# A change to a kernel

A Trainium2 kernel in raw Bass for eight cores. Each change is traced through the code before it is run; then its result is given, and at the end why.

## The inputs

From the reference program:

~~~python
kernel_name = 'mk_seq_postln_d1_jaxref_2048_784d1f'
def setup_inputs(seed: int = 0):
    np.random.seed(seed)
    _w = jnp.asarray
    def _L0_attn_setup():
        import jax, jax.numpy as jnp
        import numpy as np
        NUM_HEADS = 16
        HEAD_DIM = 128
        key = jax.random.key(seed)
        x = jax.random.normal(key, (2, 2048, 2048), dtype=jnp.float32)
        return {'x': x}
    _L0_attn_in = _L0_attn_setup()
    def _L0_ffn_setup():
        import jax, jax.numpy as jnp
        import numpy as np
        from jax import lax
        H = 2048
        I = 1408
        E = 16
        TOP_K = 6
        IS = 2 * I
        def _swiglu(x, w13_, w2_):
            gu = x @ w13_.T
            g, u = jnp.split(gu, 2, axis=-1)
            return jax.nn.silu(g) * u @ w2_.T
        key = jax.random.key(seed)
        ks = jax.random.split(key, 6)
        return {'hidden_states': jax.random.normal(ks[0], (1, 2048, H), jnp.float32), 'gate_w': jax.random.normal(ks[1], (E, H), jnp.float32) * 0.02, 'w13': jax.random.normal(ks[2], (E, 2 * I, H), jnp.float32) * 0.02, 'w2': jax.random.normal(ks[3], (E, H, I), jnp.float32) * 0.02, 'sw13': jax.random.normal(ks[4], (2 * IS, H), jnp.float32) * 0.02, 'sw2': jax.random.normal(ks[5], (H, IS), jnp.float32) * 0.02}
    _L0_ffn_in = _L0_ffn_setup()
    _d = {
        "L0_attn_x": _L0_attn_in["x"],
        "L0_ffn_gate_w": _L0_ffn_in["gate_w"],
        "L0_ffn_w13": _L0_ffn_in["w13"],
        "L0_ffn_w2": _L0_ffn_in["w2"],
        "L0_ffn_sw13": _L0_ffn_in["sw13"],
        "L0_ffn_sw2": _L0_ffn_in["sw2"],
    }
    _x0 = _d["L0_attn_x"]
    _d["L0_attn_x"] = jax.random.normal(jax.random.fold_in(jax.random.key(seed), 1), (4, 2048, 2048), dtype=_x0.dtype)
    del _x0
    return _d
~~~

## The kernel

This version passes the check below. Parts that the changes do not touch are left out, as marked.

~~~python
import numpy as np
import ml_dtypes
import concourse.bass as bass
import concourse.mybir as mybir
from concourse import bacc
from concourse.bass_utils import run_bass_kernel_spmd
F32 = mybir.dt.float32
BF16 = mybir.dt.bfloat16
I32 = mybir.dt.int32
I16 = mybir.dt.int16
U32 = mybir.dt.uint32
U8 = mybir.dt.uint8
AF = mybir.ActivationFunctionType
ALU = mybir.AluOpType
AX = mybir.AxisListType
B = 4
L = 2048
H = 2048
NH = 16
NT = 8
NE = 16
IC = 11
SCALE = 1.0 / float(np.sqrt(128.0))
CBIG = 1.0e30
CAP = 1024
TORD = [0, 4, 1, 5, 2, 6, 3, 7]
N_LIST = [16, 14, 12, 10, 8, 6, 4, 2]
SEQ = [0, 7, 1, 6, 2, 5, 3, 4]
STEPS = 8 * NH
LAG = 6
VW = 130
JORD = [x for i in range(11) for x in (i, 11 + i)]
SJORD = [x for i in range(22) for x in (i, 22 + i)]
def build_program(nc):
    d_xmy = nc.dram_tensor("xmy", [1024, H], F32, kind="ExternalInput").ap()
    d_xv = nc.dram_tensor("xv", [NH, 128, L], F32, kind="ExternalInput").ap()
    d_xk = nc.dram_tensor("xk", [NH, 128, L], F32, kind="ExternalInput").ap()
    d_w13 = nc.dram_tensor("w13t", [NE, 11, 128, 4096], F32, kind="ExternalInput").ap()
    d_sw13 = nc.dram_tensor("sw13t", [22, 128, 4096], F32, kind="ExternalInput").ap()
    d_w2 = nc.dram_tensor("w2t", [NE, 4, 128, IC * 512], F32, kind="ExternalInput").ap()
    d_sw2 = nc.dram_tensor("sw2t", [8, 128, IC * 512], F32, kind="ExternalInput").ap()
    d_gw = nc.dram_tensor("gwt", [16, 128, 16], F32, kind="ExternalInput").ap()
    d_id = nc.dram_tensor("identb", [128, 128], BF16, kind="ExternalInput").ap()
    d_mask = nc.dram_tensor("maskb", [128, 256], BF16, kind="ExternalInput").ap()
    d_one = nc.dram_tensor("onesb", [128, 128], BF16, kind="ExternalInput").ap()
    d_lts = nc.dram_tensor("ltsm", [128, 128], BF16, kind="ExternalInput").ap()
    d_gcon = nc.dram_tensor("gcon", [128, 48], F32, kind="ExternalInput").ap()
    d_tokid = nc.dram_tensor("tokid", [128, 8], I32, kind="ExternalInput").ap()
    d_out = nc.dram_tensor("out", [1024, H], F32, kind="ExternalOutput").ap()
    d_x1 = nc.dram_tensor("x1rows", [1024, H], BF16, kind="Internal").ap()
    d_list = nc.dram_tensor("toklist", [128 * 128, 1], I32, kind="Internal").ap()
    d_ybase = nc.dram_tensor("ybase", [128, NE * 32], F32, kind="ExternalInput").ap()
    d_y = nc.dram_tensor("yrows", [2 * CAP, H], BF16, kind="Internal").ap()
    d_yaddr = nc.dram_tensor("yaddr", [1, NE * 32], I32, kind="Internal").ap()
    y_bytes = d_y.bitcast(U8).rearrange("r c -> (r c)")
    from contextlib import ExitStack
    with ExitStack() as ctx:
        def sb(name, cols, dt):
            return ctx.enter_context(nc.sbuf_tensor(name, [128, cols], dt))
        def sem(name):
            return ctx.enter_context(nc.semaphore(name))
        stream = sb("stream", NT * H, F32)
        xt = sb("xt", NT * H, BF16)
        arena = sb("arena", 25600, BF16)
# ... lines 65 to 79 left out
        ps_big = ctx.enter_context(nc.psum_tensor("pb_big", [128, 2048], F32))
        ps_small = ctx.enter_context(nc.psum_tensor("pb_small", [128, 1024], F32))
        pbth = [ctx.enter_context(nc.psum_tensor(f"pbt{i}", [128, 1024], BF16)) for i in "AB"]
# ... lines 83 to 101 left out
        s_pvev = sem("s_pvev")
# ... lines 103 to 107 left out
        s_cast = sem("s_cast")
# ... lines 109 to 116 left out
        s_filled = sem("s_filled")
        s_ids = sem("s_ids")
        s_list = sem("s_list")
        s_xr = [sem(f"s_xr{i}") for i in range(4)]
        s_tr = [sem("s_tr0"), sem("s_tr1")]
        s_trev = [sem("s_trev0"), sem("s_trev1")]
        s_m1g = sem("s_m1g")
        s_m1u = sem("s_m1u")
        s_silu = sem("s_silu")
        s_mul = sem("s_mul")
        s_m2 = sem("s_m2")
        s_m2ev = [sem("s_m2ev0"), sem("s_m2ev1")]
        s_y = [sem(f"s_y{i}") for i in range(8)]
        s_cb = [sem(f"s_cb{i}") for i in range(3)]
        s_cbz = sem("s_cbz")
        s_addr = sem("s_addr")
        s_yz = sem("s_yz")
        s_addrd = sem("s_addrd")
        s_comb = sem("s_comb")
        def ar(off, n):
            return arena[:, off:off + n]
        VB = [xt[:, 2080 * i:2080 * i + 16 * VW] for i in range(3)]
        KTB = [ar(15360 + 2048 * i, 2048) for i in range(2)]
        KIN = [wbufs[i][:].bitcast(F32) for i in range(2)]
        VIN = [wbufs[2 + i][:].bitcast(F32) for i in range(2)]
        IDT, ONE = idb[:], oneb[:]
        def units(i):
            ncols = N_LIST[SEQ[i % 8]] * 128
            return [(0, 1024), (1024, ncols)] if i % 2 == 0 else [(0, ncols)]
        def unit_no(i, u):
            return 3 * (i // 2) + (u if i % 2 == 0 else 2)
        def s_psum(i):
            return ps_big if i % 2 == 0 else ps_small
        def p_buf(i):
            r = i // 2 % 3
            return xt[:, 6240 + 2048 * r:8288 + 2048 * r] if i % 2 == 0 else xt[:, 12384 + 1024 * r:13408 + 1024 * r]
        def pt_buf(i):
            r = i // 2 % 5
            return ar(2048 * r, 2048) if i % 2 == 0 else ar(10240 + 1024 * r, 1024)
        def pt_use(i):
            return 16 * (i // 10 + 1)
        def o_psum(i):
            return pbth[i % 2][:].bitcast(F32)
        def junk(n):
            return ar(16384, H) if n == 0 else ar(0, H)
        XR0, CB0, H0 = 0, 8192, 14336
        ZERO = ar(H0 + 10080, 512)
        GWS = ar(H0 + 11008, 256)
        def scratch(off, cols):
            return ar(H0 + 4096 + 2 * off, 2 * cols).bitcast(F32)
        def st_tile(tt):
            return stream[:, tt * H:(tt + 1) * H]
        def x1r(tt):
            return ar(tt * H, H)
        def xrow(t):
            return ar(XR0 + (t % 4) * H, H)
        def yslot(i):
            return ar(CB0 + i * 512, 512)
        def cbuf(t):
            return ar(CB0 + (t % 3) * H, H)
        def hcol(k, half):
            return ar(H0 + k * 1024 + half * 512, 512)
        def m1_no(e, k):
            return 22 + e * 11 + k
        def m2_bank(n):
            return pbs[n % 6][:, 0:512]
        def turn_after(g, i):
            return 3 * g + i if i < 3 and 3 * g + i < 8 else None
        def m2_no(e, g, i):
            return 64 + e * 32 + g * 8 + i
        def xr_use(e, t):
            return 2 * e + t // 4 + 1
        def cb_use(e, t):
            return (8 * e + t) // 3 + 1
        def cslot(e, t):
            return (8 * e + t) % 3
        with nc.Block() as block:
            @block.sync
            def _(E):
                def load_k(h):
                    if h >= 2:
                        E.wait_ge(s_kcast, h - 1)
                    E.dma_start(out=KIN[h % 2], in_=d_xk[h]).then_inc(s_kin[h % 2], 16)
                def load_v(h):
                    if h >= 2:
                        E.wait_ge(s_vcast, h - 1)
                    E.dma_start(out=VIN[h % 2], in_=d_xv[h]).then_inc(s_vin[h % 2], 16)
                load_k(0)
                load_v(0)
                load_k(1)
                load_v(1)
                for i in range(STEPS):
                    h, idx = divmod(i, 8)
                    ncols = N_LIST[SEQ[idx]] * 128
                    if idx == 0 and h + 2 < NH:
                        load_k(h + 2)
                    elif idx == 4 and h + 2 < NH:
                        load_v(h + 2)
                    E.wait_ge(s_exp, unit_no(i, 1) + 1)
                    if i >= 10:
                        E.wait_ge(s_pv, i - 9)
                    E.dma_start_transpose(out=pt_buf(i)[:, 0:ncols].rearrange("p (k r) -> p k r", r=128),
                                          in_=p_buf(i)[:, 0:ncols]).then_inc(s_pt[i % 10], 16)
                    if h == 0:
                        tt = SEQ[idx]
                        E.dma_start(out=st_tile(tt), in_=d_xmy[tt * 128:(tt + 1) * 128, :]).then_inc(s_xin[tt], 16)
                E.wait_ge(s_fill, 1)
                E.dma_start(out=d_list.rearrange("(p c) o -> p (c o)", p=128), in_=tlist[:]
                            ).then_inc(s_filled, 16)
                for idx, tt in enumerate(SEQ):
                    E.wait_ge(s_cast, idx + 1)
                    E.dma_start_transpose(
                        out=xt[:].rearrange("p (hc t) -> p hc t", hc=16)[:, :, tt * 128:(tt + 1) * 128],
                        in_=x1r(tt)).then_inc(s_xt, 16)
                for tt in SEQ:
                    E.dma_start(out=d_x1[tt * 128:(tt + 1) * 128, :], in_=x1r(tt)).then_inc(s_x1, 16)
                for a in range(2 * CAP // 128):
                    E.dma_start(out=d_y[a * 128:(a + 1) * 128, :].rearrange("p (k c) -> p k c", c=512),
                                in_=ZERO.unsqueeze(1).to_broadcast([128, 4, 512])).then_inc(s_yz, 16)
                E.wait_ge(s_addr, 1)
                E.dma_start(out=d_yaddr, in_=scratch(1280, 512)[0:1, :].bitcast(I32)).then_inc(s_addrd, 16)
                E.wait_ge(s_ids, 16 * 48)
                E.dma_start(out=tlist[:], in_=d_list.rearrange("(p c) o -> p (c o)", p=128)
                            ).then_inc(s_list, 16)
                E.wait_ge(s_addrd, 16)
                for e in range(NE):
                    if e > 1:
                        E.wait_ge(s_comb, 8 * (e - 1))
                    for g in range(4):
                        n0 = e * 32 + g * 8
                        regs = [E.alloc_register(f"yaddr{n0 + i}") for i in range(8)]
                        E.load(regs, d_yaddr[0:1, n0:n0 + 8])
                        at = [E.snap(r, donate=True) for r in regs]
                        for i in range(8):
                            n = m2_no(e, g, i)
                            rows = y_bytes[bass.ds(at[i], 128 * 2 * H)].rearrange("(p c) -> p c", p=128)
                            E.wait_ge(s_m2ev[n % 2], n // 2 + 1)
                            E.dma_start(out=rows[:, 0:1024], in_=yslot(i).bitcast(U8),
                                        bounds_check="skip_entire_dma").then_inc(s_y[i], 16)
                        for r in regs:
                            E.free_register(r)
                for idx, tt in enumerate(SEQ):
                    E.wait_ge(s_ln, NT + idx + 1)
                    E.dma_start(out=d_out[tt * 128:(tt + 1) * 128, :], in_=st_tile(tt)
# ... lines 261 to 263 left out
            def _(E):
                def cast_k(h):
                    E.wait_ge(s_kin[h % 2], 16 * (h // 2 + 1))
                    if h >= 2:
                        E.wait_ge(s_qk, 12 * (h - 1))
                    E.tensor_copy(KTB[h % 2], KIN[h % 2]).then_inc(s_kcast, 1)
                def cast_v(h):
                    E.wait_ge(s_vin[h % 2], 16 * (h // 2 + 1))
                    if h >= 3:
                        E.wait_ge(s_pv, 8 * (h - 2))
                    E.tensor_copy(VB[h % 3].rearrange("p (kt d) -> p kt d", d=VW)[:, :, 0:128],
                                  VIN[h % 2].rearrange("p (kt d) -> p kt d", d=128)).then_inc(s_vcast, 1)
                def load_w13(j):
                    if j >= 22 + NE * 11:
                        return
                    if j >= 4:
                        E.wait_ge(s_m1u, j - 3)
                    src = d_sw13[j] if j < 22 else d_w13[(j - 22) // 11, (j - 22) % 11]
                    E.dma_start(out=wbufs[j % 4][:], in_=src).then_inc(s_w13[j % 4], 16)
                def load_w2(wj):
                    if wj >= 8 + NE * 4:
                        return
                    if wj >= 2:
                        E.wait_ge(s_m2, 8 * (wj - 1))
                    src = d_sw2[wj] if wj < 8 else d_w2[(wj - 8) // 4, (wj - 8) % 4]
                    E.dma_start(out=wsbufs[wj % 2][:], in_=src).then_inc(s_w2[wj % 2], 16)
                def fetch_rows(e, t):
                    if e >= NE:
                        return
                    if t >= 4:
                        E.wait_ge(s_tr[1], 8 * e + t - 3)
                    elif e > 0:
                        E.wait_ge(s_tr[1], 8 * e + t - 3)
                    E.indirect_dma_start(
                        out=xrow(t), out_offset=None, in_=d_x1,
                        in_offset=bass.IndirectOffsetOnAxis(
                            ap=tlist[:, e * 8 + t:e * 8 + t + 1].bitcast(U32), axis=0),
                        bounds_check=last_row, oob_is_err=False).then_inc(s_xr[t % 4], 16)
                def fetch_y(e, t):
# ... lines 303 to 309 left out
                    E.indirect_dma_start(
                        out=ar(CB0 + cslot(e, t) * H, H), out_offset=None, in_=d_y,
                        in_offset=bass.IndirectOffsetOnAxis(
                            ap=cidx[:, t * 16 + e:t * 16 + e + 1].bitcast(U32), axis=0),
                        bounds_check=last_y, oob_is_err=False).then_inc(s_cb[cslot(e, t)], 16)
                last_row, last_y, last_id = (E.alloc_register(n) for n in ("last_row", "last_y", "last_id"))
                E.reg_mov(last_row, 1023)
                E.reg_mov(last_y, 2 * CAP - 1)
                E.reg_mov(last_id, 128 * 128 - 1)
                for h in range(NH):
                    cast_k(h)
                    cast_v(h)
                    if h == 1:
                        E.dma_start(out=GWS.rearrange("p (a b) -> p a b", b=16),
                                    in_=d_gw.rearrange("a p b -> p a b")).then_inc(s_gw, 16)
                E.wait_ge(s_kcast, NH)
                E.wait_ge(s_vcast, NH)
                E.wait_ge(s_pv, STEPS)
                for j in range(2):
                    load_w13(j)
# ... lines 330 to 337 left out
                        E.wait_ge(s_idx, 1)
                        E.wait_ge(s_filled, 16)
                    if j >= 3:
                        for n in range(6 * (j - 3), 6 * (j - 2)):
                            tt, r = divmod(n, 6)
                            E.indirect_dma_start(
                                out=d_list, out_offset=bass.IndirectOffsetOnAxis(
                                    ap=ridx[:, n:n + 1].bitcast(U32), axis=0),
                                in_=tokid[:, tt:tt + 1], in_offset=None,
                                bounds_check=last_id, oob_is_err=False).then_inc(s_ids, 16)
                for wj in range(4):
                    load_w2(wj + 2)
                for j in range(11, 22):
                    load_w13(j + 4)
                    if j == 13:
                        E.wait_ge(s_list, 16)
                        E.wait_ge(s_x1, 16 * NT)
                        for t in range(4):
                            fetch_rows(0, t)
                for wj in range(4, 8):
                    if wj < 6:
                        for t in ((4, 5, 6), (7,))[wj - 4]:
                            fetch_rows(0, t)
                    load_w2(wj + 2)
                E.wait_ge(s_cbz, 1)
                for e in range(NE):
                    for k in range(11):
                        load_w13(m1_no(e, k) + 4)
                        if k == 1:
                            for t in range(3):
                                fetch_y(e - 1, t)
                        elif 4 <= k <= 8:
                            fetch_y(e - 1, k - 1)
                        if k in (2, 3, 9, 10):
                            fetch_rows(e + 1, {2: 0, 3: 1, 9: 2, 10: 3}[k])
# ... lines 373 to 380 left out
            def _(E):
                def scores(i):
                    h, idx = divmod(i, 8)
                    ncols = N_LIST[SEQ[idx]] * 128
                    for u, (lo, hi) in enumerate(units(i)):
                        n = unit_no(i, u)
                        if n >= 3:
                            E.wait_ge(s_exp, n - 2)
                        last = hi == ncols
                        for c in range(lo, hi, 512):
                            w = min(512, hi - c)
                            ins = E.matmul(s_psum(i)[:, c:c + w], KTB[h % 2][:, ncols - 128:ncols],
                                           KTB[h % 2][:, c:c + w], start=True, stop=not (last and c + w == hi))
                        if last:
                            ins = E.matmul(s_psum(i)[:, ncols - 256:ncols], IDT, maskb[:], start=False, stop=True)
                        ins.then_inc(s_qk, 1)
                def values(i):
                    h, idx = divmod(i, 8)
                    N = N_LIST[SEQ[idx]]
                    E.wait_ge(s_pt[i % 10], pt_use(i))
                    if i >= 2:
                        E.wait_ge(s_pvev, i - 1)
                    for kt in range(N):
                        ins = E.matmul(o_psum(i)[:, 0:129], pt_buf(i)[:, kt * 128:(kt + 1) * 128],
                                       VB[h % 3][:, kt * VW:kt * VW + 129],
                                       start=(kt == 0), stop=(kt == N - 1))
                    ins.then_inc(s_pv, 1)
                E.wait_ge(s_const, 32)
                E.wait_ge(s_fill, 1)
                for i in range(STEPS + LAG):
                    if i < STEPS:
                        h = i // 8
                        if i % 8 == 0:
                            E.wait_ge(s_kcast, h + 1)
                        scores(i)
                    if i >= LAG:
                        h = (i - LAG) // 8
                        if (i - LAG) % 8 == 0:
                            E.wait_ge(s_vcast, h + 1)
                        values(i - LAG)
                E.wait_ge(s_constc, 16 * 5)
                E.wait_ge(s_gw, 16)
                E.wait_ge(s_xt, 16 * NT)
                for hc in range(16):
                    for tt in range(NT):
                        ins = E.matmul(pb4[:, tt * 16:(tt + 1) * 16],
                                       xt[:, hc * 1024 + tt * 128: hc * 1024 + (tt + 1) * 128],
                                       GWS[:, hc * 16:(hc + 1) * 16],
                                       start=(hc == 0 and tt == 0), stop=(hc == 15 and tt == NT - 1),
                                       skip_group_check=True)
                ins.then_inc(s_gmm, 1)
                def positions():
                    mask = ar(H0 + 10752, 128)
                    E.wait_ge(s_msk, 1)
                    E.matmul(pb5[:, 0:128], ltsb[:], mask, start=True, stop=False, skip_group_check=True)
                    for t in range(NT):
                        for t2 in range(t + 1, NT):
                            E.matmul(pb5[:, t2 * 16:(t2 + 1) * 16], ONE, mask[:, t * 16:(t + 1) * 16],
                                     start=False, stop=False, skip_group_check=True)
                    for t in range(NT):
                        ins = E.matmul(pb5[:, 128:144], ONE, mask[:, t * 16:(t + 1) * 16],
                                       start=False, stop=(t == NT - 1), skip_group_check=True)
                    ins.then_inc(s_pos, 1)
                def m1(j, widths):
                    wbuf = wbufs[j % 4]
                    E.wait_ge(s_w13[j % 4], 16 * (j // 4 + 1))
                    for part, (free, done) in enumerate(((s_silu, s_m1g), (s_mul, s_m1u))):
                        if j > 0:
                            E.wait_ge(free, j)
                        for hc in range(16):
                            for half in range(2):
                                dst = pbs[2 * part + half][:, 0:512]
                                rhs = xt[:, hc * 1024 + half * 512: hc * 1024 + (half + 1) * 512]
                                if widths is not None:
                                    dst = dst.shape_from_register(widths[half])
                                    rhs = rhs.shape_from_register(widths[half])
# ... lines 457 to 459 left out
                def m2(n, wj, t, width):
                    if n >= 6:
                        E.wait_ge(s_m2ev[n % 2], n // 2 - 2)
                    dst = m2_bank(n)
                    if width is not None:
                        dst = dst.shape_from_register(width)
                    for ici in range(IC):
                        rhs = wsbufs[wj % 2][:, ici * 512:(ici + 1) * 512]
                        if width is not None:
                            rhs = rhs.shape_from_register(width)
                        ins = E.matmul(dst, ar(H0 + ici * 1024 + t * 128, 128), rhs,
                                       start=(ici == 0), stop=(ici == IC - 1), skip_group_check=True)
                    ins.then_inc(s_m2, 1)
                def turn_rows(e, t):
                    if e >= NE:
                        return
                    E.wait_ge(s_xr[t % 4], 16 * xr_use(e, t))
                    for b in range(2):
                        if 8 * e + t > 0:
                            E.wait_ge(s_trev[b], 8 * e + t)
                        for q in range(8):
                            hc = 8 * b + q
                            ins = E.transpose(pbth[b][:, q * 128:(q + 1) * 128],
                                              xrow(t)[:, hc * 128:(hc + 1) * 128], IDT)
                        ins.then_inc(s_tr[b], 1)
                def shared_m2(ihalf):
                    E.wait_ge(s_mul, 11 * (ihalf + 1))
                    if ihalf == 0:
                        E.wait_ge(s_idx, 1)
                    for wj in range(4 * ihalf, 4 * ihalf + 4):
                        E.wait_ge(s_w2[wj % 2], 16 * (wj // 2 + 1))
                        for tt in range(NT):
                            m2(wj * 8 + tt, wj, tt, None)
                            if wj >= 4 and turn_after(wj - 4, tt) is not None:
                                turn_rows(0, turn_after(wj - 4, tt))
                    for b in range(2):
                        E.wait_ge(s_m2ev[b], 16 * (ihalf + 1))
# ... lines 497 to 508 left out
                for e in range(NE):
# ... lines 510 to 514 left out
                    for b in range(2):
                        E.wait_ge(s_trev[b], 8 * (e + 1))
                    for k in range(11):
                        m1(m1_no(e, k), mine[0:2])
                    E.wait_ge(s_mul, m1_no(e, 11))
                    for g in range(4):
                        wj = 8 + e * 4 + g
                        E.wait_ge(s_w2[wj % 2], 16 * (wj // 2 + 1))
                        for i, t in enumerate(TORD):
                            m2(m2_no(e, g, i), wj, t, mine[2 + i])
                            if turn_after(g, i) is not None:
                                turn_rows(e + 1, turn_after(g, i))
                    for b in range(2):
                        E.wait_ge(s_m2ev[b], 32 + 16 * (e + 1))
            @block.vector
            def _(E):
                E.memset(tlist[:], 4095)
                E.memset(ZERO, 0.0)
                for i in range(3):
                    E.memset(VB[i].rearrange("p (kt d) -> p kt d", d=VW)[:, :, 128:130], 1.0)
                E.drain().then_inc(s_fill, 1)
                def peak(i):
                    for u, (lo, hi) in enumerate(units(i)):
                        E.wait_ge(s_qk, unit_no(i, u) + 1)
                        c = i % 8 + 16 * u
                        E.reduce_max(stv[:, c:c + 1], s_psum(i)[:, lo:hi], axis=AX.X, negate=True)
                def shift(i):
                    dst, first = stv[:, 8 + i % 8:9 + i % 8], stv[:, i % 8:i % 8 + 1]
                    if i % 2 == 0:
                        ins = E.tensor_scalar(dst, first, stv[:, 16 + i % 8:17 + i % 8], SCALE,
                                              op0=ALU.min, op1=ALU.mult)
                    else:
                        ins = E.tensor_scalar(dst, first, SCALE, None, op0=ALU.mult)
                    ins.then_inc(s_max, 1)
                def total(j):
                    E.wait_ge(s_pv, j + 1)
                    E.reciprocal(stv[:, 24 + j % 8:25 + j % 8], o_psum(j)[:, 128:129])
                def add_out(j):
                    h, idx = divmod(j, 8)
                    s = SEQ[idx]
                    if h == 0:
                        E.wait_ge(s_xin[s], 16)
                    dst = stream[:, s * H + h * 128: s * H + (h + 1) * 128]
                    E.scalar_tensor_tensor(out=dst, in0=o_psum(j)[:, 0:128], scalar=stv[:, 24 + j % 8:25 + j % 8],
                                           in1=dst, op0=ALU.mult, op1=ALU.add).then_inc(s_pvev, 1)
                def ln_sum(idx):
                    E.reduce_sum(stv[:, 32 + idx:33 + idx], st_tile(SEQ[idx]), axis=AX.X)
                for i in range(STEPS + LAG + 1):
                    if i < STEPS:
                        peak(i)
                    if i >= LAG + 1:
                        total(i - LAG - 1)
                    E.drain()
                    if i < STEPS:
                        shift(i)
                    if i >= LAG + 1:
                        add_out(i - LAG - 1)
                    if i - LAG - 1 >= STEPS - 8:
                        E.drain()
                        ln_sum(i - LAG - 1 - (STEPS - 8))
                def ln_stats(n, g):
                    c = 4 * g
                    E.wait_ge(s_sq, NT * n + 4 * (g + 1))
                    E.drain()
                    mean, var, t = stv[:, 48 + c:52 + c], stv[:, 56 + c:60 + c], stv[:, 64 + c:68 + c]
                    rstd, nb = stv[:, 72 + c:76 + c], stv[:, 80 + c:84 + c]
                    E.tensor_scalar(mean, stv[:, 32 + c:36 + c], 1.0 / H, None, op0=ALU.mult)
                    E.tensor_scalar(var, stv[:, 40 + c:44 + c], 1.0 / H, None, op0=ALU.mult)
                    E.drain()
                    E.tensor_mul(t, mean, mean)
                    E.drain()
                    E.tensor_sub(var, var, t)
                    E.drain()
                    E.tensor_scalar(var, var, 1e-5, None, op0=ALU.add)
                    E.drain().then_inc(s_var, 1)
                    E.wait_ge(s_std, 2 * n + g + 1)
                    E.reciprocal(rstd, stv[:, 88 + c:92 + c])
                    E.drain()
                    E.tensor_mul(t, rstd, rstd)
                    E.drain()
                    E.tensor_mul(t, t, var)
                    E.drain()
                    E.tensor_scalar(t, t, -0.5, 1.5, op0=ALU.mult, op1=ALU.add)
                    E.drain()
                    E.tensor_mul(rstd, rstd, t)
                    E.drain()
                    E.scalar_tensor_tensor(out=nb, in0=mean, scalar=-1.0, in1=rstd, op0=ALU.mult, op1=ALU.mult)
                    E.drain()
                for g in range(2):
                    ln_stats(0, g)
                    for idx in range(4 * g, 4 * g + 4):
                        tt = SEQ[idx]
                        E.tensor_scalar(x1r(tt), st_tile(tt), stv[:, 48 + idx:49 + idx], stv[:, 72 + idx:73 + idx],
                                        op0=ALU.subtract, op1=ALU.mult).then_inc(s_cast, 1)
                def te(ap):
                    return ap.rearrange("p (t e) -> p t e", e=16)
                def over_e(ap):
                    return ap.unsqueeze(2).to_broadcast([128, 8, 16])
                def over_t(ap):
                    return ap.unsqueeze(1).to_broadcast([128, 8, 16])
                lg, ex, mk, cc = (scratch(128 * i, 128) for i in range(4))
                hot, prod = scratch(512, 768), scratch(1280, 768)
                m8, i8f = scratch(2048, 64), scratch(2112, 64)
                i8 = scratch(2176, 64).bitcast(U32)
                ml, tsum, den = scratch(2240, 8), scratch(2248, 8), scratch(2256, 8)
                maskb = ar(H0 + 10752, 128)
                def choose():
                    E.wait_ge(s_gmm, 1)
# ... lines 623 to 636 left out
                    E.tensor_tensor(
                        hot.rearrange("p (t r e) -> p t r e", t=8, r=6),
                        i8f.rearrange("p (t r) -> p t r", r=8)[:, :, 0:6].unsqueeze(3).to_broadcast([128, 8, 6, 16]),
                        gcon[:, 0:16].unsqueeze(1).unsqueeze(1).to_broadcast([128, 8, 6, 16]), op=ALU.is_equal)
                    E.drain()
                    E.reduce_sum(te(mk), hot.rearrange("p (t r e) -> p t e r", t=8, r=6), axis=AX.X)
# ... lines 643 to 657 left out
                def place():
# ... lines 659 to 690 left out
                    E.tensor_tensor(
                        prod.rearrange("p (t r e) -> p t r e", t=8, r=6),
                        hot.rearrange("p (t r e) -> p t r e", t=8, r=6),
                        te(cp).unsqueeze(2).to_broadcast([128, 8, 6, 16]), op=ALU.mult)
                    E.drain()
                    E.reduce_sum(pos[:, 0:48], prod.rearrange("p (a e) -> p a e", e=16), axis=AX.X)
# ... lines 697 to 699 left out
                    for half, cnt in ((0, na), (1, nb)):
                        E.tensor_scalar(nview[:, half, :], cnt, 1.0, None, op0=ALU.max)
                    for i, t in enumerate(TORD):
                        E.tensor_scalar(ge[:, i * 16:(i + 1) * 16], (na, nb)[t // 4], 128.0 * (t % 4), 511.0,
                                        op0=ALU.is_gt, op1=ALU.mult)
# ... lines 705 to 709 left out
                    E.tensor_tensor(
                        prod[:, 0:512].bitcast(I32).rearrange("p (e g i) -> p e g i", g=4, i=8),
                        scratch(2440, 512).rearrange("p (e g i) -> p e g i", g=4, i=8),
                        ge.rearrange("p (i e) -> p e i", e=16).unsqueeze(2).to_broadcast([128, 16, 4, 8]), op=ALU.add)
                    E.drain().then_inc(s_addr, 1)
                def mul(j):
                    k = j if j < 11 else (j - 11) % 11
                    E.wait_ge(s_m1u, j + 1)
                    E.wait_ge(s_silu, j + 1)
                    for half in range(2):
                        ins = E.tensor_mul(hcol(k, half), sgs[half][:], pbs[2 + half][:, 0:512])
                    ins.then_inc(s_mul, 1)
                def shared_ev(wj):
                    q, hb = divmod(wj, 2)
                    for tt in range(NT):
                        n = wj * 8 + tt
                        c0 = tt * H + (q % 2) * 1024 + hb * 512
                        dst = stream[:, c0:c0 + 512]
                        E.wait_ge(s_m2, n + 1)
                        E.scalar_tensor_tensor(out=dst, in0=m2_bank(n), scalar=1.0, in1=dst,
                                               op0=ALU.mult, op1=ALU.add).then_inc(s_m2ev[n % 2], 1)
                        if wj >= 4 and turn_after(wj - 4, tt) is not None:
                            turned(0, turn_after(wj - 4, tt))
                def turned(e, t):
                    if e >= NE:
                        return
                    E.wait_ge(s_tr[0], 8 * e + t + 1)
                    E.tensor_copy(xt[:].rearrange("p (hc c) -> p hc c", hc=16)[:, 0:8, t * 128:(t + 1) * 128],
                                  pbth[0][:].rearrange("p (a b) -> p a b", a=8)).then_inc(s_trev[0], 1)
                def combine(e, t):
                    if e < 0:
                        return
                    E.wait_ge(s_cb[cslot(e, t)], 16 * cb_use(e, t))
                    E.scalar_tensor_tensor(out=st_tile(t), in0=ar(CB0 + cslot(e, t) * H, H),
                                           scalar=comb[:, t * 16 + e:t * 16 + e + 1], in1=st_tile(t),
                                           op0=ALU.mult, op1=ALU.add).then_inc(s_comb, 1)
                E.wait_ge(s_ln, NT)
                choose()
                E.wait_ge(s_x1, 16 * NT)
                mul(0)
                place()
                for j in range(1, 11):
                    if j == 4:
                        E.wait_ge(s_addrd, 16)
                        E.wait_ge(s_yz, 16 * (2 * CAP // 128))
                    mul(j)
                for wj in range(4):
                    shared_ev(wj)
                E.wait_ge(s_x1, 16 * NT)
                E.memset(ar(CB0, 3 * H), 0.0).then_inc(s_cbz, 1)
                for j in range(11, 22):
                    mul(j)
                for wj in range(4, 8):
                    shared_ev(wj)
                E.drain()
                for e in range(NE):
                    for k in range(11):
                        mul(m1_no(e, k))
                        if 3 <= k:
                            combine(e - 1, k - 3)
                    if e > 0:
                        E.wait_ge(s_comb, 8 * e)
                    for g in range(4):
                        for i in range(8):
                            n = m2_no(e, g, i)
                            if n % 2 == 0:
# ... lines 776 to 778 left out
                                E.tensor_copy(yslot(i), m2_bank(n)).then_inc(s_m2ev[0], 1)
                            if turn_after(g, i) is not None:
                                turned(e + 1, turn_after(g, i))
                for t in range(8):
                    combine(NE - 1, t)
                E.drain()
                for idx in range(8):
                    ln_sum(idx)
                for g in range(2):
                    ln_stats(1, g)
                    for idx in range(4 * g, 4 * g + 4):
                        tt = SEQ[idx]
                        E.tensor_scalar(st_tile(tt), st_tile(tt), stv[:, 48 + idx:49 + idx], stv[:, 72 + idx:73 + idx],
                                        op0=ALU.subtract, op1=ALU.mult).then_inc(s_ln, 1)
            @block.scalar
            def _(E):
                for dst, src in ((IDT, d_id), (maskb[:], d_mask)):
                    E.dma_start(out=dst, in_=src).then_inc(s_const, 16)
                for dst, src in ((ONE, d_one), (ltsb[:], d_lts), (gcon[:], d_gcon), (tokid[:], d_tokid),
                                 (scratch(2440, 512), d_ybase)):
                    E.dma_start(out=dst, in_=src).then_inc(s_constc, 16)
                for i in range(STEPS):
                    E.wait_ge(s_max, i + 1)
                    if i >= 6:
                        E.wait_ge(s_pt[(i - 6) % 10], pt_use(i - 6))
                    for lo, hi in units(i):
                        E.activation(p_buf(i)[:, lo:hi], s_psum(i)[:, lo:hi], AF.Exp,
                                     bias=stv[:, 8 + i % 8:9 + i % 8], scale=SCALE).then_inc(s_exp, 1)
                def ln_squares(n):
                    for idx, tt in enumerate(SEQ):
                        if n == 0:
                            E.wait_ge(s_pvev, 8 * (NH - 1) + idx + 1)
                        else:
                            E.wait_ge(s_comb, 8 * (NE - 1) + tt + 1)
                        if idx > 0:
                            E.wait_ge(s_sq, NT * n + idx)
                        E.activation(junk(n), st_tile(tt), AF.Square, accum_out=stv[:, 40 + idx:41 + idx]
                                     ).then_inc(s_sq, 1)
                def ln_std(n, g):
                    E.wait_ge(s_var, 2 * n + g + 1)
                    E.activation(stv[:, 88 + 4 * g:92 + 4 * g], stv[:, 56 + 4 * g:60 + 4 * g], AF.Sqrt
                                 ).then_inc(s_std, 1)
                ln_squares(0)
                for idx, tt in enumerate(SEQ):
                    if idx % 4 == 0:
                        ln_std(0, idx // 4)
                    E.wait_ge(s_cast, idx + 1)
                    E.activation(st_tile(tt), st_tile(tt), AF.Identity, bias=stv[:, 80 + idx:81 + idx],
                                 scale=stv[:, 72 + idx:73 + idx]).then_inc(s_ln, 1)
                E.wait_ge(s_gmx, 1)
                E.activation(scratch(128, 128), scratch(0, 128), AF.Exp).then_inc(s_gexp, 1)
                def silu(j):
                    E.wait_ge(s_m1g, j + 1)
                    if j > 0:
                        E.wait_ge(s_mul, j)
                    for half in range(2):
                        ins = E.activation(sgs[half][:], pbs[half][:, 0:512], AF.Silu)
                    ins.then_inc(s_silu, 1)
                def turned(e, t):
                    if e >= NE:
                        return
                    E.wait_ge(s_tr[1], 8 * e + t + 1)
                    E.activation(xt[:].rearrange("p (hc c) -> p hc c", hc=16)[:, 8:16, t * 128:(t + 1) * 128],
                                 pbth[1][:].rearrange("p (a b) -> p a b", a=8), AF.Copy).then_inc(s_trev[1], 1)
# ... lines 843 to 845 left out
                    turned(0, t)
                for e in range(NE):
                    for k in range(11):
                        silu(m1_no(e, k))
                    E.wait_ge(s_cbz, 1)
                    if e > 0:
                        E.wait_ge(s_comb, 8 * e)
                    for g in range(4):
                        for i in range(8):
                            n = m2_no(e, g, i)
                            if n % 2 == 1:
                                E.wait_ge(s_m2, n + 1)
                                if e * 4 + g > 0:
                                    E.wait_ge(s_y[i], 16 * (e * 4 + g))
                                E.activation(yslot(i), m2_bank(n), AF.Copy).then_inc(s_m2ev[1], 1)
                            if turn_after(g, i) is not None:
                                turned(e + 1, turn_after(g, i))
                ln_squares(1)
                ln_std(1, 0)
                ln_std(1, 1)
    return nc
def _host_prep(L0_ffn_gate_w, L0_ffn_w13, L0_ffn_w2, L0_ffn_sw13, L0_ffn_sw2):
    gw = np.asarray(L0_ffn_gate_w, dtype=np.float32)
    w13 = np.asarray(L0_ffn_w13, dtype=np.float32)
    w2 = np.asarray(L0_ffn_w2, dtype=np.float32)
    sw13 = np.asarray(L0_ffn_sw13, dtype=np.float32)
    sw2 = np.asarray(L0_ffn_sw2, dtype=np.float32)
    w13t = w13.reshape(16, 22, 128, 16, 128).transpose(0, 1, 4, 3, 2).reshape(16, 22, 128, 2048)
    w13t = np.ascontiguousarray(
        w13t[:, JORD].reshape(16, 11, 2, 128, 2048).transpose(0, 1, 3, 2, 4).reshape(16, 11, 128, 4096))
    sw13t = sw13.reshape(44, 128, 16, 128).transpose(0, 3, 2, 1).reshape(44, 128, 2048)
    sw13t = np.ascontiguousarray(
        sw13t[SJORD].reshape(22, 2, 128, 2048).transpose(0, 2, 1, 3).reshape(22, 128, 4096))
    w2t = np.ascontiguousarray(
        w2.transpose(0, 2, 1).reshape(16, 11, 128, 4, 512).transpose(0, 3, 2, 1, 4).reshape(16, 4, 128, 5632))
    sw2t = np.ascontiguousarray(
        sw2.T.reshape(2, 11, 128, 4, 512).transpose(0, 3, 2, 1, 4).reshape(8, 128, 5632))
    gwt = np.ascontiguousarray(gw.T.reshape(16, 128, 16))
    identb = np.eye(128, dtype=ml_dtypes.bfloat16)
    dd = np.arange(128)[:, None]
    kl = np.arange(128)[None, :]
    onesb = np.ones((128, 128), dtype=ml_dtypes.bfloat16)
    masks = np.zeros((2, 128, 256), dtype=np.float32)
    masks[1, :, 0:128] = -CBIG
    masks[:, :, 128:256] = -CBIG * (kl > dd)
    masks = masks.astype(ml_dtypes.bfloat16)
    lts = (dd < kl).astype(ml_dtypes.bfloat16)
    ee = np.arange(16, dtype=np.float32)
    gcon = np.broadcast_to(np.concatenate([ee, ee % 2 * CAP, ee * 8])[None, :], (128, 48)).copy()
    tokid = np.ascontiguousarray(np.arange(1024, dtype=np.int32).reshape(8, 128).T)
    e, g, i = np.meshgrid(np.arange(16), np.arange(4), np.arange(8), indexing="ij")
    yb = (e % 2 * CAP + np.array(TORD)[i] * 128) * (2 * H) + g * 1024
    ybase = np.broadcast_to(yb.reshape(1, -1).astype(np.float32), (128, 512)).copy()
    return (w13t, sw13t, w2t, sw2t, gwt, identb, onesb, masks,
            lts, gcon, tokid, ybase)
def _row_tiles(role):
    return [(N_LIST[s] - 1 - role) for s in range(8)]
def kernel(L0_attn_x, L0_ffn_gate_w, L0_ffn_w13, L0_ffn_w2, L0_ffn_sw13, L0_ffn_sw2):
# ... lines 904 to 910 left out
    for c in range(8):
        b, role = c // 2, c % 2
        tiles = _row_tiles(role)
        rows = np.concatenate([np.arange(t * 128, (t + 1) * 128) for t in tiles])
        xk = x[b].reshape(16, 128, NH, 128)[[t ^ role for t in range(16)]]
        in_maps.append({
            "xmy": np.ascontiguousarray(x[b][rows]),
            "xv": np.ascontiguousarray(xk.transpose(2, 1, 0, 3).reshape(NH, 128, L)),
            "xk": np.ascontiguousarray(xk.transpose(2, 3, 0, 1).reshape(NH, 128, L)),
            "w13t": w13t,
            "sw13t": sw13t,
# ... lines 922 to 934 left out
    for c in range(8):
        b, role = c // 2, c % 2
        o = res.results[c]["out"]
        for s, t in enumerate(_row_tiles(role)):
            out[b, t * 128:(t + 1) * 128, :] = o[s * 128:(s + 1) * 128, :]
    return out
~~~

## The check

Each version is built for the chip and then run in the instruction-level simulator with its race detector on. The run must end, and the outputs must be finite and agree with the reference within bounds. A version can fail by a data race, a semaphore race, a deadlock, NaN or inf, wrong values, a read of memory that it has not written, or a refusal by the build. The simulator fills memory that was never written with NaN and refuses most reads of bytes that still belong to an earlier tile.

## Change 1, to the kernel above

~~~diff
--- before.py
+++ after.py
@@ -131,6 +131,7 @@
         s_cbz = sem("s_cbz")
         s_addr = sem("s_addr")
         s_yz = sem("s_yz")
+        s_zero = sem("s_zero")
         s_addrd = sem("s_addrd")
         s_comb = sem("s_comb")
         def ar(off, n):
@@ -160,7 +161,6 @@
         def junk(n):
             return ar(16384, H) if n == 0 else ar(0, H)
         XR0, CB0, H0 = 0, 8192, 14336
-        ZERO = ar(H0 + 10080, 512)
         GWS = ar(H0 + 11008, 256)
         def scratch(off, cols):
             return ar(H0 + 4096 + 2 * off, 2 * cols).bitcast(F32)
@@ -208,9 +208,8 @@
                 for i in range(STEPS):
                     h, idx = divmod(i, 8)
                     ncols = N_LIST[SEQ[idx]] * 128
-                    if idx == 0 and h + 2 < NH:
+                    if idx == 2 and h + 2 < NH:
                         load_k(h + 2)
-                    elif idx == 4 and h + 2 < NH:
                         load_v(h + 2)
                     E.wait_ge(s_exp, unit_no(i, 1) + 1)
                     if i >= 10:
@@ -230,11 +229,11 @@
                         in_=x1r(tt)).then_inc(s_xt, 16)
                 for tt in SEQ:
                     E.dma_start(out=d_x1[tt * 128:(tt + 1) * 128, :], in_=x1r(tt)).then_inc(s_x1, 16)
-                for a in range(2 * CAP // 128):
-                    E.dma_start(out=d_y[a * 128:(a + 1) * 128, :].rearrange("p (k c) -> p k c", c=512),
-                                in_=ZERO.unsqueeze(1).to_broadcast([128, 4, 512])).then_inc(s_yz, 16)
                 E.wait_ge(s_addr, 1)
                 E.dma_start(out=d_yaddr, in_=scratch(1280, 512)[0:1, :].bitcast(I32)).then_inc(s_addrd, 16)
+                E.wait_ge(s_zero, 1)
+                for a in range(2 * CAP // 128):
+                    E.dma_start(out=d_y[a * 128:(a + 1) * 128, :], in_=xrow(3)).then_inc(s_yz, 16)
                 E.wait_ge(s_ids, 16 * 48)
                 E.dma_start(out=tlist[:], in_=d_list.rearrange("(p c) o -> p (c o)", p=128)
                             ).then_inc(s_list, 16)
@@ -352,6 +351,7 @@
                     if j == 13:
                         E.wait_ge(s_list, 16)
                         E.wait_ge(s_x1, 16 * NT)
+                        E.wait_ge(s_yz, 16 * (2 * CAP // 128))
                         for t in range(4):
                             fetch_rows(0, t)
                 for wj in range(4, 8):
@@ -529,7 +529,6 @@
             @block.vector
             def _(E):
                 E.memset(tlist[:], 4095)
-                E.memset(ZERO, 0.0)
                 for i in range(3):
                     E.memset(VB[i].rearrange("p (kt d) -> p kt d", d=VW)[:, :, 128:130], 1.0)
                 E.drain().then_inc(s_fill, 1)
@@ -559,19 +558,6 @@
                                            in1=dst, op0=ALU.mult, op1=ALU.add).then_inc(s_pvev, 1)
                 def ln_sum(idx):
                     E.reduce_sum(stv[:, 32 + idx:33 + idx], st_tile(SEQ[idx]), axis=AX.X)
-                for i in range(STEPS + LAG + 1):
-                    if i < STEPS:
-                        peak(i)
-                    if i >= LAG + 1:
-                        total(i - LAG - 1)
-                    E.drain()
-                    if i < STEPS:
-                        shift(i)
-                    if i >= LAG + 1:
-                        add_out(i - LAG - 1)
-                    if i - LAG - 1 >= STEPS - 8:
-                        E.drain()
-                        ln_sum(i - LAG - 1 - (STEPS - 8))
                 def ln_stats(n, g):
                     c = 4 * g
                     E.wait_ge(s_sq, NT * n + 4 * (g + 1))
@@ -600,7 +586,23 @@
                     E.drain()
                     E.scalar_tensor_tensor(out=nb, in0=mean, scalar=-1.0, in1=rstd, op0=ALU.mult, op1=ALU.mult)
                     E.drain()
-                for g in range(2):
+                for i in range(STEPS + LAG + 1):
+                    j = i - LAG - 1
+                    if i < STEPS:
+                        peak(i)
+                    if j >= 0:
+                        total(j)
+                    E.drain()
+                    if i < STEPS:
+                        shift(i)
+                    if j >= 0:
+                        add_out(j)
+                    if j >= STEPS - 8:
+                        E.drain()
+                        ln_sum(j - STEPS + 8)
+                    if j not in (STEPS - 5, STEPS - 1):
+                        continue
+                    g = 0 if j == STEPS - 5 else 1
                     ln_stats(0, g)
                     for idx in range(4 * g, 4 * g + 4):
                         tt = SEQ[idx]
@@ -751,7 +753,7 @@
                 for j in range(1, 11):
                     if j == 4:
                         E.wait_ge(s_addrd, 16)
-                        E.wait_ge(s_yz, 16 * (2 * CAP // 128))
+                        E.memset(xrow(3), 0.0).then_inc(s_zero, 1)
                     mul(j)
                 for wj in range(4):
                     shared_ev(wj)
@@ -804,8 +806,9 @@
                     for lo, hi in units(i):
                         E.activation(p_buf(i)[:, lo:hi], s_psum(i)[:, lo:hi], AF.Exp,
                                      bias=stv[:, 8 + i % 8:9 + i % 8], scale=SCALE).then_inc(s_exp, 1)
-                def ln_squares(n):
-                    for idx, tt in enumerate(SEQ):
+                def ln_squares(n, g):
+                    for idx in range(4 * g, 4 * g + 4):
+                        tt = SEQ[idx]
                         if n == 0:
                             E.wait_ge(s_pvev, 8 * (NH - 1) + idx + 1)
                         else:
@@ -818,10 +821,11 @@
                     E.wait_ge(s_var, 2 * n + g + 1)
                     E.activation(stv[:, 88 + 4 * g:92 + 4 * g], stv[:, 56 + 4 * g:60 + 4 * g], AF.Sqrt
                                  ).then_inc(s_std, 1)
-                ln_squares(0)
+                ln_squares(0, 0)
+                ln_std(0, 0)
+                ln_squares(0, 1)
+                ln_std(0, 1)
                 for idx, tt in enumerate(SEQ):
-                    if idx % 4 == 0:
-                        ln_std(0, idx // 4)
                     E.wait_ge(s_cast, idx + 1)
                     E.activation(st_tile(tt), st_tile(tt), AF.Identity, bias=stv[:, 80 + idx:81 + idx],
                                  scale=stv[:, 72 + idx:73 + idx]).then_inc(s_ln, 1)
@@ -860,8 +864,9 @@
                                 E.activation(yslot(i), m2_bank(n), AF.Copy).then_inc(s_m2ev[1], 1)
                             if turn_after(g, i) is not None:
                                 turned(e + 1, turn_after(g, i))
-                ln_squares(1)
+                ln_squares(1, 0)
                 ln_std(1, 0)
+                ln_squares(1, 1)
                 ln_std(1, 1)
     return nc
 def _host_prep(L0_ffn_gate_w, L0_ffn_w13, L0_ffn_w2, L0_ffn_sw13, L0_ffn_sw2):
~~~

### Trace

1. The hunks, in order.
   - A new semaphore `s_zero`.
   - `ZERO` (arena 24416..24928) is removed.
   - Sync: `load_k(h + 2)` and `load_v(h + 2)` both move to idx 2 (KIN, VIN, `s_kin`, `s_vin`).
   - Sync: the d_y zeroing now reads `xrow(3)`, comes after the yaddr DMA and waits on `s_zero` (`s_yz`).
   - Gpsimd: at j == 13 it also waits `s_yz` 256.
   - Vector: the `ZERO` memset goes.
   - Vector: `ln_stats(0, g)` and the four `x1r` writes per group move inside the attention loop, at j = 123 and j = 127 (stv, arena, `s_cast`, `s_var`).
   - Vector: the `s_yz` wait at j == 4 becomes `E.memset(xrow(3), 0.0)` with `s_zero`.
   - Scalar: `ln_squares` and `ln_std` are split by group, for n = 0 and n = 1.

2. Loads at idx 2. For h = 0, `load_k(2)` waits `s_kcast` 1 and `load_v(2)` waits `s_vcast` 1. Both casts need only the first loads. For h = 5, `load_v(7)` waits `s_vcast` 6, and `cast_v(5)` waits `s_pv` 24, which is heads 0 to 2. For h = 13, `load_v(15)` waits `s_vcast` 14, whose cast waits `s_pv` 88. None of these needs a transpose at step 8h+2 or later, so no cycle forms. Each buffer is reloaded only after its cast.

3. Does the new zero source overwrite live bytes? `xrow(3)` is arena 6144..8192, the same bytes as `x1r(3)`. Its readers are the transpose into xt and the store to d_x1. Vector passed `s_gmm` in `choose`, and PE reached that increment only after `s_xt` 128. Vector also waits `s_x1` 128 before `mul(0)`. Both readers are finished before the memset.

4. Can `s_zero` deadlock? Vector at j == 4 waits `s_addrd` 16. Sync issues that DMA after `s_addr` and before it waits `s_zero`, so the two are in a workable order. Gpsimd reaches j == 13 later and waits for 16 DMAs of 16, which is 256 and matches. The shapes agree: [128, 2048] bf16 on both sides.

5. The removed vector wait on `s_yz` guarded `hcol(9, ...)` and `hcol(10, ...)`, which overlap the old `ZERO`; that buffer is gone. It also ordered zeroing before the first yrow writes. Now gpsimd waits `s_yz` before `fetch_rows(0, 0)`. PE waits `s_xr` before its row transposes, then runs m2 number 64, and sync waits `s_m2ev`. The chain holds. `fetch_rows(0, 3)` refills `xrow(3)` after the same wait.

6. The scalar split, n = 0. Scalar finishes its 128 exps, then `ln_squares(0, 0)` waits `s_pvev` 121, 122, 123, 124. The add_out of j = 123 gives the 124th. `s_sq` reaches 4, vector proceeds to `s_var` 1, scalar gives `s_std` 1. Group 1 then takes `s_pvev` 125 to 128. For n = 1, group 0 gives `s_sq` 12, `s_var` 3, `s_std` 3, matching the waits 8+4, 2+0+1 and 2+0+1. No hang arises here. Scalar junk at arena 16384..18432 lies on old KTB bytes, and all scores are complete once `s_max` is 128.

7. The moved vector block at j = 123 (i = 130). At that point vector has waited only `s_pv` 124, so values(0) to values(123) are complete. Values 124 to 127 remain. Group 0 covers SEQ[0..3] = 0, 7, 1, 6, with these writes:
   - `x1r(0)`: arena 0..2048
   - `x1r(7)`: 14336..16384
   - `x1r(1)`: 2048..4096
   - `x1r(6)`: 12288..14336

8. Which P-transposed buffers are still live?
   - `pt_buf(124)`: r = 62 % 5 = 2, so 4096..6144, of which 1536 columns are used.
   - `pt_buf(125)`: 10240 + 2048 = 12288, with N_LIST[5] = 6, so 12288..13056.
   - `pt_buf(126)`: r = 3, so 6144..8192.
   - `pt_buf(127)`: 10240 + 3072 = 13312, with N_LIST[4] = 8, so 13312..14336.

   `x1r(0)`, `x1r(1)` and `x1r(7)` miss all four. `x1r(6)` covers both `pt_buf(125)` and `pt_buf(127)`.

9. Does any wait hold the `x1r(6)` write until those are read? The only waits between are `s_sq` 4 and `s_std` 1, both from scalar. Scalar's latest direct wait on `s_pt` is for step 121 (i = 127 waits i-6). Its `s_pvev` waits come from vector itself. Nothing covers transposes 125 and 127 or values(125).

   On the PE side, values(127) waits `s_pvev` 126, which needs add_out(125) at i = 132, after the `x1r(6)` write at i = 130. So PE reads 13312..14336 after vector wrote there. The transposing DMA 127 writes the same bytes with no order against vector. Values(125) waits `s_pvev` 124, already given, and runs freely beside the normalisation. The overlap is real and unordered.

10. A second place follows from the early `s_cast`. Sync, after issuing step 127's transpose, waits `s_cast` 1 and transposes `x1r(0)` into xt columns hc*1024 + 0..128. With hc = 0 that is xt 0..128. Head 15 uses `VB[15 % 3]` = `VB[0]`, xt 0..2080, which values(124) to values(127) still read. Formerly `s_cast` could not rise before `s_pv` 128; now it rises after 124. DMA transposes 124 to 127 may also still be reading p_buf bytes in xt. The Trainium skill's DMA page says that issue on one queue does not order completion between DMAs, and that only the completion semaphore does; sync has no such wait there.

11. Group 1 at j = 127 comes after `s_pv` 128, so its own arena writes are clean. The hidden parts of `place` and `choose` do not bear on steps 8 to 10.

12. Ranking: steps 2 to 6 closed. The `x1r(6)` write against `pt_buf(125)` and `pt_buf(127)`, and the xt transpose against `VB[0]`, are accesses to the same SBUF bytes with no ordering, present on every schedule. Wrong values could follow from them, but the race detector should meet the unordered pair first. The forecast is a data race at the tail of attention.

Verdict before the run: it fails with a data race (chance of passing: 3 in 100).

### Result

The version failed with a data race.

~~~text
RaceCondition: Single-core race (core 0)
WRITE(arena) without proper synchronization with prior op READ(arena) which is PE instruction #1577, but this WRITE is only synchronized with PE instructions through #1564.
Prior Instruction I-5034 :  PE Matmult wait:S[s_pvev]>=124 out=[dt.float32@pbtB_set:[[512, 128], [1, 129]]] in=[dt.bfloat16@xt_set:[[16384, 128], [1, 129]], dt.bfloat16@arena_set+12288:[[25600, 128], [1, 128]]] start_tensor_calc=True stop_tensor_calc=False tile_size=(128, 128) tile_position=(0, 0) 
Current Instruction I-29120 : DVE TensorScalarPtr out=[dt.bfloat16@arena_set+12288:[[25600, 128], [1, 2048]]] in=[dt.float32@stream_set+12288:[[16384, 128], [1, 2048]], dt.float32@stat_set+51:[[96, 128], [1, 1]], dt.float32@stat_set+75:[[96, 128], [1, 1]]] op0=AluOpType.subtract reverse0=False op1=AluOpType.mult reverse1=False apply_transpose=False is_tensor_scalar_addr=False is_scalar_tensor_tensor=False is_tensor_tensor_scan=False negate_second_output=False  update:S[s_cast]++1
~~~

## Trying a fix

Steps 8 and 9 found it: the PE read of arena 12288 under `s_pvev` 124 is values(125), and the DVE write with statistics 51 and 75 is `x1r(6)`. That write needs `s_pv` 128; so do step 10's transposes into `xt`.

~~~diff
--- before.py
+++ after.py
@@ -223,4 +223,5 @@
                 E.dma_start(out=d_list.rearrange("(p c) o -> p (c o)", p=128), in_=tlist[:]
                             ).then_inc(s_filled, 16)
+                E.wait_ge(s_pv, STEPS)
                 for idx, tt in enumerate(SEQ):
                     E.wait_ge(s_cast, idx + 1)
@@ -605,5 +606,5 @@
                     g = 0 if j == STEPS - 5 else 1
                     ln_stats(0, g)
-                    for idx in range(4 * g, 4 * g + 4):
+                    for idx in range(3 * g, 3 + 5 * g):
                         tt = SEQ[idx]
                         E.tensor_scalar(x1r(tt), st_tile(tt), stv[:, 48 + idx:49 + idx], stv[:, 72 + idx:73 + idx],
~~~

Group 0 now writes only `x1r(0)`, `x1r(7)` and `x1r(1)`, clear of every live `pt_buf`. `x1r(6)` follows `total(127)`. The ranges 0..3 and 3..8 keep eight `s_cast` counts in order, and `ln_stats(0, 1)` leaves columns 51 and 75 alone. Sync's wait for `s_pv` 128 covers `VB[0]` and the last reads of `p_buf`, and PE reaches it without `s_cast`. The remaining risk is a fault in the moved zeroing, which rests partly on left-out lines. Chance of passing: 88 in 100.

The patched version passed the check.

The pass shows that the two hunks together let the run end with the race gone; the patched version was not run on a chip. The patch cures the fault. `x1r(6)` gives up its place at j = 123, and the transposes of `x1r(0)`, `x1r(7)` and `x1r(1)` into xt give up their start before `s_pv` 128, which `VB[0]` requires. No run tested sync's `s_pv` wait alone, so its need rests on step 10.

## Why change 1 failed

The deciding rule comes from the message (a write by an engine other than PE is ordered only after the PE instructions that its engine has waited for, directly or through another engine) and from the code's waits: the waits on `s_sq` and `s_std` add no PE instruction later than `s_pv` 124 had already covered. Before the change, the `x1r` loop stood after the whole attention loop, behind `s_pv` 128.

On a chip. The Trainium skill's architecture overview calls unsynchronised access by two engines a real hazard, and `values(127)` needs `s_pvev` 126, given only after the write over `pt_buf(127)` was issued.

The trace in hindsight. The forecast of the trace was right. Steps 7 to 9 decided it, and the message names their pair for `pt_buf(125)`.

One count is false. Step 6 says "Scalar finishes its 128 exps"; there are 128 steps, but even steps have two units, so 64 * 3 = 192 activations. Nothing rests on it.

Step 10's second fault, the transpose of `x1r(0)` into xt over `VB[0]` and the `p_buf` bytes, recounts correctly, but no run reported it. In the patched version `s_cast` still rises before `s_pv` 128, and sync's own wait holds the transposes; each `values(i)` has waited its `s_pt`, so that wait covers the `p_buf` reads too.

The later pass agrees with steps 2 to 6 closing the loads, the zeroing and the semaphore counts in the simulator.

To carry over. When a normalise or write-back block is moved into the loop before it, take the semaphore value reached at the new place, list the iterations still in flight, and compare their rotating buffers' addresses with the moved writes, including DMAs that the moved increments release.
